# Causal linear attention between two routed top-2 expert feed-forward passes

A Trainium2 kernel in raw Bass, and a series of changes to it. Each change is traced through the code, then its result is given.

The kernel applies a routed feed-forward pass, a causal linear-attention layer and a second routed feed-forward pass to tokens held as tiles of 128 rows in `x`. `NT` is 16: ACT reads `lo_f` up to column 29 of `KT = TOPK * NT`, `T` is a power of two, and `banks[:, 2 + c, :]` must stay within eight banks. The expert passes walk `NS` slots through rings of three buffers: SP loads weights, Pool gathers and scatters rows, PE multiplies, and ACT and DVE move results out of PSUM. Attention uses two buffers for most operands, PE runs `attn(i)` while it projects tile i + 2, and a running `state` carries the earlier tiles. Each engine has its own program, and only semaphore counts order one engine against another.

## The inputs

The reference program's inputs, by name, type and shape:

~~~text
L0_attn_x: float32 [1, 2048, 128]
L0_attn_mask: bool [256, 256]
L0_attn_Wq: float32 [128, 128]
L0_attn_bq: float32 [128]
L0_attn_Wk: float32 [128, 128]
L0_attn_bk: float32 [128]
L0_attn_Wv: float32 [128, 128]
L0_attn_bv: float32 [128]
L0_attn_Wo: float32 [128, 128]
L0_attn_bo: float32 [128]
L0_ffn_Wg: float32 [128, 8]
L0_ffn_W1: float32 [8, 128, 512]
L0_ffn_b1: float32 [8, 512]
L0_ffn_W2: float32 [8, 512, 128]
L0_ffn_b2: float32 [8, 128]
~~~

## The kernel

This version passes the check below. Parts that the changes do not touch are left out, as marked.

~~~python
from contextlib import ExitStack
import concourse.bass as bass
from concourse import mybir
F32 = mybir.dt.float32
F32R = mybir.dt.float32r
BF16 = mybir.dt.bfloat16
I32 = mybir.dt.int32
U32 = mybir.dt.uint32
ALU = mybir.AluOpType
ACT = mybir.ActivationFunctionType
AX = mybir.AxisListType
P = 128
RING = 3
def at_least(eng, sem, value):
    if isinstance(value, int) and value <= 0:
        return
    eng.wait_ge(sem, value)
def macaron_kernel(nc, x_d, Wa, ba, Wg, W1b, W2, b2, out_d):
    T, D = x_d.shape[1], x_d.shape[2]
    E, DF = W2.shape[0], W2.shape[1]
    H, DH = 16, D // 16
    NT = T // P
    FC = DF // P
    TOPK = 2
    NS = (TOPK * T + E * (P - 1)) // P
    QD = 3 * D
    VE = DH + 1
    LN_EPS, ATT_EPS = 1e-5, 1e-6
    CH = 4
    WARM_COUNTS, WARM_HOTS, WARM_INVERSE, WARM_EXPERTS, WARM_ATTENTION, WARM_PROJECT = 8, 4, 4, 8, 9, 4
    NC = NT // CH
    KT = TOPK * NT
    HOTS = ((0, 8), (8, 16), (16, 20))
    ACT_Q, POOL_Q = 20, 30
    assert D == P and NS % RING == 0 and T & (T - 1) == 0
    with ExitStack() as ctx:
        def sb(name, shape, dt=F32):
            return ctx.enter_context(nc.sbuf_tensor(name, shape, dt))
        def sem(name):
            return ctx.enter_context(nc.semaphore(name))
        banks = ctx.enter_context(nc.psum_tensor("banks", [P, 8, 512], F32))
# ... lines 42 to 128 left out
        xg = sb("xg", [P, RING, P])
        xgT = sb("xgT", [P, RING, P])
        h_pre = sb("h_pre", [P, RING, DF])
        h_act = sb("h_act", [P, RING, DF])
        y_tile = sb("y_tile", [P, RING, P])
        y_back = sb("y_back", [P, TOPK, NT, P])
        xn_ring = sb("xn_ring", [P, 2, P])
        xa = sb("xa", [P, 2, P])
        xaT = sb("xaT", [P, 2, P])
        neg = sb("neg", [P, 2, 2 * P])
        expo = sb("expo", [P, 2, 2 * P])
        qk = sb("qk", [P, 2, 2 * P])
        vx = sb("vx", [P, 2, VE, H])
        qT = sb("qT", [P, 2, P])
        kv = sb("kv", [P, 2, DH, P])
        state = sb("state", [P, H * VE])
        prod = sb("prod", [P, VE * P])
        local = sb("local", [P, VE, H])
        nd = sb("nd", [P, VE, H])
        den = sb("den", [P, H])
        rden = sb("rden", [P, H])
        merged = sb("merged", [P, 2, P])
        mT = sb("mT", [P, 2, P])
        xn_rows = [nc.dram_tensor(f"xn_rows{f}", [T, D], F32).ap() for f in range(2)]
        y_rows = [nc.dram_tensor(f"y_rows{f}", [TOPK * T + NS * P, D], F32).ap() for f in range(2)]
# ... lines 154 to 176 left out
        gathered = [sem(f"gathered{r}") for r in range(RING)]
        scattered = [sem(f"scattered{r}") for r in range(RING)]
        xg_ps, xg_sb, h_ps, h_biased, h_gelu = map(sem, ("xg_ps", "xg_sb", "h_ps", "h_biased", "h_gelu"))
        y_ps, y_sb = map(sem, ("y_ps", "y_sb"))
        y_loaded = [[sem(f"y_loaded{k}_{c}") for c in range(NC)] for k in range(TOPK)]
        xa_sb, xa_ps, xaT_sb, qkv_ps = map(sem, ("xa_sb", "xa_ps", "xaT_sb", "qkv_ps"))
        neg_sb, exp_sb, v_sb, phi_sb = map(sem, ("neg_sb", "exp_sb", "v_sb", "phi_sb"))
        qT_ps, qT_sb, kv_sb, prefix_ps = map(sem, ("qT_ps", "qT_sb", "kv_sb", "prefix_ps"))
        state_ps, state_sb = map(sem, ("state_ps", "state_sb"))
        prod_sb, local_sb, nd_sb, den_sb, rden_sb = map(sem, ("prod_sb", "local_sb", "nd_sb", "den_sb", "rden_sb"))
        merged_sb, m_ps, mT_sb, proj_ps, x_attn = map(sem, ("merged_sb", "m_ps", "mT_sb", "proj_ps", "x_attn"))
        x_final, out_stored = sem("x_final"), sem("out_stored")
        spare_ready = sem("spare_ready")
        xg_bank = banks[:, 0, 0:P]
        def y_bank(r): return banks[:, 5 + r, 0:P]
        def h_bank(r): return banks[:, 2 + r, :]
        w_allT_bank = banks[:, 1, 0:P]
        def xnT_bank(c): return banks[:, 2 + c, :]
        PARTS = (((0, NT // 2), (NT // 2, NT)), ((0, NT - 2), (NT - 2, NT)))
        def logit_bank(f, k):
            bank, first = (((6, 0), (0, 0)), ((3, H * VE), (0, 0)))[f][k]
            return banks[:, bank, first:first + NT * E]
        def parts_done(f, k):
            return len(PARTS[0]) * f + k + 1
# ... lines 201 to 206 left out
        def xn_tail_bank(t): return banks[:, (1, 2, 4, 5)[t % 4], 0:P]
# ... lines 208 to 210 left out
        def slots(eng, body):
            for r in range(RING):
                body(r, r)
            with eng.Fori(1, NS // RING - 1) as j:
                for r in range(RING):
                    body(j * RING + r, r)
            for r in range(RING):
                body(NS - RING + r, r)
        block = ctx.enter_context(nc.Block())
        @block.sync
        def _(sp):
            x_v = x_d[0].rearrange("(t p) d -> p t d", p=P)
            for c in range(NC):
                sp.dma_start(x[:, c * CH:(c + 1) * CH, :], x_v[:, c * CH:(c + 1) * CH, :]).then_inc(x_in[c], 16)
            sp.dma_start(wg[:, :], Wg).then_inc(wg_in, 16)
            sp.dma_start(w2[:, :].rearrange("p (e n) -> p e n", n=P),
                         W2.rearrange("e (c p) d -> p (e c) d", p=P)).then_inc(w2_in, 16)
            sp.dma_start(w_attn[:, :], Wa).then_inc(attn_in, 16)
            sp.dma_start(bias[:, :], ba).then_inc(attn_in, 16)
            for t in range(NT):
                sp.dma_start(b2_rep[t * E:(t + 1) * E, :], b2).then_inc(b2_in, 16)
            for f in range(2):
                if f == 0:
                    rows = xn_rows[0].rearrange("(t p) d -> p t d", p=P)
                    for c in range(NC):
                        sp.wait_ge(xn_ready, CH * (c + 1))
                        sp.dma_start(rows[:, c * CH:(c + 1) * CH, :], xn[:, c * CH:(c + 1) * CH, :]).then_inc(xn_stored, 16)
                else:
                    rows = xn_rows[1].rearrange("(t p) d -> t p d", p=P)
                    for t in range(NT):
                        sp.wait_ge(xn_ready, NT + t + 1)
                        sp.wait_ge(xn_stored, 16 * (NC + t))
                        sp.dma_start(rows[t], xn_ring[:, t % 2, :]).then_inc(xn_stored, 16)
                sp.wait_ge(experts_ready, f + 1)
                base = NS * f
                def stage(i, r):
                    e = sp.value_load(expert_i[0:1, bass.ds(i, 1)], min_val=0, max_val=E - 1)
                    at_least(sp, h_ps, base + i - RING + 1)
                    at_least(sp, h_biased, base + i - RING + 1)
                    sp.dma_start(w1b[:, r, :], W1b[bass.ds(e, 1), :, :].rearrange("a p n -> (a p) n")).then_inc(w1b_in[r], 16)
                slots(sp, stage)
                for r in range(RING):
                    sp.wait_ge(scattered[r], 16 * (NS // RING) * (f + 1))
                back_rows = y_rows[f][0:TOPK * T, :].rearrange("(k t p) d -> k p t d", k=TOPK, p=P)
                for c in range(NC):
                    for k in range(TOPK):
                        sp.dma_start(y_back[:, k, c * CH:(c + 1) * CH, :],
                                     back_rows[k, :, c * CH:(c + 1) * CH, :]).then_inc(y_loaded[k][c], 16)
            out_v = out_d[0].rearrange("(t p) d -> p t d", p=P)
            for c in range(NC):
                sp.wait_ge(x_final, CH * (c + 1))
                sp.dma_start(out_v[:, c * CH:(c + 1) * CH, :], x[:, c * CH:(c + 1) * CH, :]).then_inc(out_stored, 16)
            sp.wait_ge(out_stored, 16 * NC)
        @block.gpsimd
        def _(pool):
# ... lines 266 to 269 left out
            g.memset(before[:, :, :], 1.0).then_inc(const_step, 1)
            g.memset(head_mask[:, :, :], 1.0).then_inc(const_step, 1)
            pool.wait_ge(const_step, 5)
            g.affine_select(out=ident[:, :], in_=ident[:, :], compare_op=ALU.not_equal, fill=1.0, base=0,
                            pattern=[[-1, P]], channel_multiplier=1).then_inc(consts, 1)
# ... lines 275 to 288 left out
            g.affine_select(out=head_mask[:, :, :], in_=head_mask[:, :, :], compare_op=ALU.is_ge, fill=0.0, base=0,
                            pattern=[[0, VE], [-DH, H]], channel_multiplier=1).then_inc(const_step, 1)
            pool.wait_ge(const_step, 6)
            g.affine_select(out=head_mask[:, :, :], in_=head_mask[:, :, :], compare_op=ALU.is_ge, fill=0.0,
                            base=DH - 1, pattern=[[0, VE], [DH, H]], channel_multiplier=-1).then_inc(consts, 1)
            g.memset(tile_mask[:, :], 1.0).then_inc(const_step, 1)
            pool.wait_ge(const_step, 7)
            g.affine_select(out=tile_mask[:, :], in_=tile_mask[:, :], compare_op=ALU.is_ge, fill=0.0, base=0,
                            pattern=[[-E, NT]], channel_multiplier=1).then_inc(const_step, 1)
            pool.wait_ge(const_step, 8)
            g.affine_select(out=tile_mask[:, :], in_=tile_mask[:, :], compare_op=ALU.is_ge, fill=0.0, base=E - 1,
                            pattern=[[E, NT]], channel_multiplier=-1).then_inc(const_step, 1)
# ... lines 301 to 306 left out
            g.memset(center[:, :], -1.0 / D).then_inc(const_step, 1)
            pool.wait_ge(const_step, 15)
            g.affine_select(out=center[:, :], in_=center[:, :], compare_op=ALU.not_equal, fill=1.0 - 1.0 / D, base=0,
                            pattern=[[-1, P]], channel_multiplier=1).then_inc(center_ready, 1)
            g.memset(vx[:, :, :, :], 1.0).then_inc(consts, 1)
            g.memset(state[:, :], 0.0).then_inc(consts, 1)
            pool.wait_ge(b2_in, 16 * NT)
            g.tensor_tensor(b2_blk[:, :, :], b2_rep[:, :].unsqueeze(1).to_broadcast([P, NT, P]),
                            tile_mask[:, :].unsqueeze(2).to_broadcast([P, NT, P]), ALU.mult).then_inc(b2_blk_ready, 1)
            def ffn_moves(f):
                for a in range(0, KT, KT // 4):
                    pool.wait_ge(hi_ready, 2 * f + 2 * a // KT + 1)
                    b = a + KT // 4
                    g.tensor_tensor(hi_val[:, a:b, 1, :], hi_hot[:, a:b, :],
                                    pair_no[:, a:b].unsqueeze(2).to_broadcast([P, KT // 4, NS]), ALU.mult).then_inc(pair_ready, 1)
                for q in range(POOL_Q, KT):
                    g.tensor_scalar(lo_hot[:, q, :], lane_no[:, :], lo_f[:, q:q + 1], None,
                                    ALU.is_equal).then_inc(pair_ready, 1)
                pool.wait_ge(xn_stored, 16 * (NC + NT * f))
                pool.wait_ge(table_ready, f + 1)
                lag = 7
                for n in range(NS + lag):
                    if n < NS:
                        at_least(pool, xg_ps, NS * f + n - RING + 1)
                        g.indirect_dma_start(
                            out=xg[:, n % RING, :], out_offset=None, in_=xn_rows[f][:, :],
                            in_offset=bass.IndirectOffsetOnAxis(ap=src_row[:, n:n + 1], axis=0),
                        ).then_inc(gathered[n % RING], 16)
                    i = n - lag
                    if i >= 0:
                        pool.wait_ge(y_sb, NS * f + i + 1)
                        g.indirect_dma_start(
                            out=y_rows[f][:, :],
                            out_offset=bass.IndirectOffsetOnAxis(ap=dst_row[:, i:i + 1], axis=0),
                            in_=y_tile[:, i % RING, :], in_offset=None,
                        ).then_inc(scattered[i % RING], 16)
            def reciprocal_root(k, a, b):
                pool.wait_ge(att_var, k + 1)
                g.tensor_tensor(rstd[:, a:b], var[:, a:b], minus_half[:, a:b], ALU.pow).then_inc(att_rstd, 1)
            ffn_moves(0)
            reciprocal_root(0, 0, CH)
            def outer(i):
                r = i % 2
                pool.wait_ge(phi_sb, i + 1)
                pool.wait_ge(v_sb, i + 1)
                at_least(pool, prefix_ps, i - 1)
                k4 = qk[:, r, P:2 * P].rearrange("p (h d) -> p h d", h=H).unsqueeze(1).to_broadcast([P, DH, H, DH])
                v4 = vx[:, r, 0:DH, :].unsqueeze(3).to_broadcast([P, DH, H, DH])
                o4 = kv[:, r, :, :].rearrange("p e (h d) -> p e h d", h=H)
                g.tensor_tensor(o4, k4, v4, ALU.mult).then_inc(kv_sb, 1)
            def ln3_moments(b):
                t = b * CH
                pool.wait_ge(stats_ready, NT + t + CH)
                at_least(pool, ln3_ready, b)
                st = stats[:, t:t + CH, :]
                g.tensor_tensor(halves_3[:, :, :], st[:, :, 1:3], st[:, :, 4:6], ALU.add).then_inc(ln3_step, 1)
                g.tensor_tensor(apart_3[:, :], st[:, :, 1], st[:, :, 4], ALU.subtract).then_inc(ln3_step, 1)
                pool.wait_ge(ln3_step, b * 7 + 2)
                g.tensor_tensor(halves_3[:, :, :], halves_3[:, :, :], halves_scale[:, :, :], ALU.mult).then_inc(ln3_step, 1)
                g.tensor_tensor(apart_quarter_3[:, :], apart_3[:, :], quarter[:, :], ALU.mult).then_inc(ln3_step, 1)
                pool.wait_ge(ln3_step, b * 7 + 4)
                g.tensor_tensor(apart_3[:, :], apart_3[:, :], apart_quarter_3[:, :], ALU.mult).then_inc(ln3_step, 1)
                g.tensor_tensor(var_3[:, :], halves_3[:, :, 1], eps[:, :], ALU.add).then_inc(ln3_step, 1)
                pool.wait_ge(ln3_step, b * 7 + 6)
                g.tensor_tensor(var_3[:, :], var_3[:, :], apart_3[:, :], ALU.add).then_inc(ln3_step, 1)
                pool.wait_ge(ln3_step, b * 7 + 7)
                g.tensor_tensor(rstd_3[:, t:t + CH], var_3[:, :], minus_half[:, 0:CH], ALU.pow).then_inc(ln3_root, 1)
                pool.wait_ge(ln3_root, b + 1)
                g.tensor_tensor(shift_3[:, t:t + CH], halves_3[:, :, 0], rstd_3[:, t:t + CH], ALU.mult).then_inc(ln3_ready, 1)
            def add_bo(j):
                pool.wait_ge(xa_sb, 2 * j + 2)
                x2 = x[:, 2 * j:2 * j + 2, :]
                g.tensor_tensor(x2, x2, w_fold[:, QD:].unsqueeze(1).to_broadcast([P, 2, P]), ALU.add).then_inc(bo_added, 1)
            for i in range(NT):
                outer(i)
                if i == 0:
                    reciprocal_root(1, CH, NT)
                    pool.wait_ge(fold_sb, 2)
                if i % 2 == 0:
                    add_bo(i // 2)
                if i >= CH + 2 and i % CH == 2:
                    ln3_moments(i // CH - 1)
            ln3_moments(NC - 1)
            ffn_moves(1)
        @block.scalar
        def _(act):
            s = nc.scalar
            def ffn(f):
                if f == 0:
                    for half in range(2):
                        act.wait_ge(var_ready, half + 1)
                        cols = slice(half * NT // 2, (half + 1) * NT // 2)
                        s.activation(std[:, cols], var[:, cols], ACT.Sqrt).then_inc(std_ready, 1)
                        for c in range(half * NC // 2, (half + 1) * NC // 2):
                            act.wait_ge(xnT_ps, c + 1)
                            s.copy(xnT[:, c * CH * P:(c + 1) * CH * P], xnT_bank(c)).then_inc(xnT_sb, 1)
                if f == 0:
                    act.wait_ge(fold_ps, 1)
                    s.copy(wg_mid[:, :], banks[:, 1, 0:E]).then_inc(fold_sb, 1)
                    s.copy(w_fold[:, :], banks[:, 7, :]).then_inc(fold_sb, 1)
                act.wait_ge(lo_ready, f + 1)
                for q in range(ACT_Q, POOL_Q):
                    ins = s.activation(off[:, q - ACT_Q, :], lane_no[:, :], ACT.Square, scale=-1.0,
                                       bias=lo_f[:, q:q + 1])
                ins.then_inc(off_ready, 1)
                act.wait_ge(off_ready, f + 1)
                s.activation(lo_hot[:, ACT_Q:POOL_Q, :], off[:, :, :], ACT.Relu, scale=-1.0,
                             bias=tri[:, P - 1:P]).then_inc(act_hot_ready, 1)
                s.activation(warm[:, f, 0:1], tri[:, 0:1], ACT.Exp)
                act.wait_ge(gap_ready, f + 1)
                s.activation(gap_exp[:, :], gap[:, :], ACT.Exp).then_inc(gap_exp_ready, 1)
                s.activation(warm[:, f, 1:2], tri[:, 0:1], ACT.Gelu_apprx_tanh)
                base = NS * f
                def rows(i, r):
                    act.wait_ge(xg_ps, base + i + 1)
                    at_least(act, h_ps, base + i - RING + 1)
                    s.copy(xgT[:, r, :], xg_bank).then_inc(xg_sb, 1)
                def step(i, r, lead=True):
                    if lead:
                        rows(i + 2, (r + 2) % RING)
                    act.wait_ge(h_biased, base + i + 1)
                    at_least(act, y_ps, base + i - RING + 1)
                    s.activation(h_act[:, r, :], h_pre[:, r, :], ACT.Gelu_apprx_tanh).then_inc(h_gelu, 1)
                rows(0, 0)
                rows(1, 1)
                for r in range(RING):
                    step(r, r)
                with act.Fori(1, NS // RING - 1) as j:
                    for r in range(RING):
                        step(j * RING + r, r)
                for r in range(RING):
                    step(NS - RING + r, r, lead=(r + 2 < RING))
                if f == 0:
                    s.activation(warm[:, f, 2:3], tri[:, 0:1], ACT.Exp)
                act.wait_ge(w_allT_ps, f + 1)
                s.copy(w_allT[:, :], w_allT_bank).then_inc(w_allT_sb, 1)
            ffn(0)
            def norm_3(t):
                act.wait_ge(ln3_ready, t // CH + 1)
                if t >= 2:
                    act.wait_ge(xn_stored, 16 * (NC + t - 1))
                s.activation(xn_ring[:, t % 2, :], x[:, t, :], ACT.Identity,
                             bias=shift_3[:, t:t + 1], scale=rstd_3[:, t:t + 1]).then_inc(xn_ready, 1)
            def turned_3(t, bank):
                act.wait_ge(xnT_ps, NC + t + 1)
                s.copy(xnT[:, (t % 2) * P:(t % 2 + 1) * P], bank).then_inc(xnT_sb, 1)
            def norm(i):
                if i == CH:
                    act.wait_ge(shift_ready, 2)
                at_least(act, xa_ps, i - 1)
                s.activation(xa[:, i % 2, :], x[:, i, :], ACT.Identity,
                             bias=shift[:, i:i + 1], scale=rstd[:, i:i + 1]).then_inc(xa_sb, 1)
            def pre(i):
                r = i % 2
                act.wait_ge(xa_ps, i + 1)
                at_least(act, qkv_ps, i - 1)
                s.copy(xaT[:, r, :], xa_bank).then_inc(xaT_sb, 1)
                act.wait_ge(qkv_ps, i + 1)
                at_least(act, exp_sb, i - 1)
                s.activation(neg[:, r, :], qkv_bank[:, 0:2 * P], ACT.Relu, scale=-1.0).then_inc(neg_sb, 1)
                at_least(act, kv_sb, i - 1)
                at_least(act, state_ps, i - 1)
                s.copy(vx[:, r, 0:DH, :], qkv_bank[:, 2 * P:QD].rearrange("p (h d) -> p d h", h=H)).then_inc(v_sb, 1)
                if i >= 4:
                    turned_3(i - 4, xn_bank)
                act.wait_ge(neg_sb, i + 1)
                at_least(act, phi_sb, i - 1)
                s.activation(expo[:, r, :], neg[:, r, :], ACT.Exp, scale=-1.0).then_inc(exp_sb, 1)
            def post(i):
                act.wait_ge(m_ps, i + 1)
                at_least(act, proj_ps, i - 1)
                s.copy(mT[:, i % 2, :], m_bank).then_inc(mT_sb, 1)
            act.wait_ge(consts, 14)
            act.wait_ge(shift_ready, 1)
            norm(0)
            norm(1)
            pre(0)
            pre(1)
            norm(2)
            NORM_LAG = 2 * CH
            for i in range(NT):
                act.wait_ge(qT_ps, i + 1)
                at_least(act, inter_ps, i - 1)
                s.copy(qT[:, i % 2, :], qT_bank).then_inc(qT_sb, 1)
                if i:
                    post(i - 1)
                if i + 2 < NT:
                    pre(i + 2)
                else:
                    turned_3(i - 2, xn_bank)
                if i + 3 < NT:
                    norm(i + 3)
                if i >= NORM_LAG:
                    norm_3(i - NORM_LAG)
            post(NT - 1)
            for t in range(NT - 2, NT):
                turned_3(t, xn_tail_bank(t))
# ... lines 504 to 507 left out
        def _(dve):
            v = nc.vector
            steps = [0]
            def link(ins):
                steps[0] += 1
                ins.then_inc(dve_step, 1)
                dve.wait_ge(dve_step, steps[0])
            def variance(a, b, done):
                me, mo = stats[:, a:b, 1], stats[:, a:b, 4]
                v.tensor_tensor(m_sum[:, a:b], me, mo, ALU.add).then_inc(dve_step, 1)
                v.tensor_tensor(v_sum[:, a:b], stats[:, a:b, 2], stats[:, a:b, 5], ALU.add).then_inc(dve_step, 1)
                steps[0] += 2
                link(v.tensor_tensor(m_dif[:, a:b], me, mo, ALU.subtract))
                v.tensor_scalar(mean[:, a:b], m_sum[:, a:b], 0.5, None, ALU.mult).then_inc(dve_step, 1)
                steps[0] += 1
                link(v.scalar_tensor_tensor(out=v_dif[:, a:b], in0=m_dif[:, a:b], scalar=0.25, in1=m_dif[:, a:b],
                                            op0=ALU.mult, op1=ALU.mult))
                link(v.scalar_tensor_tensor(out=v_dif[:, a:b], in0=v_sum[:, a:b], scalar=1.0 / D, in1=v_dif[:, a:b],
                                            op0=ALU.mult, op1=ALU.add))
                v.tensor_scalar(var[:, a:b], v_dif[:, a:b], LN_EPS, None, ALU.add).then_inc(done, 1)
            def attention_shift(k, a, b):
                dve.wait_ge(att_rstd, k + 1)
                v.scalar_tensor_tensor(out=shift[:, a:b], in0=mean[:, a:b], scalar=-1.0, in1=rstd[:, a:b],
                                       op0=ALU.mult, op1=ALU.mult).then_inc(shift_step, 1)
                dve.wait_ge(shift_step, k + 1)
                v.tensor_scalar(shift[:, a:b], shift[:, a:b], 1.0, None, ALU.add).then_inc(shift_ready, 1)
            def gate_and_route(f):
# ... lines 535 to 615 left out
                else:
                    link(v.tensor_tensor(gap[:, :], top[:, 1, :], top[:, 0, :], ALU.subtract))
                    dve.wait_ge(ln3_ready, NC)
                    v.tensor_tensor(gap[:, :], gap[:, :], rstd_3[:, :], ALU.mult).then_inc(gap_ready, 1)
                dve.wait_ge(gap_exp_ready, f + 1)
                link(v.tensor_scalar(gap_den[:, :], gap_exp[:, :], 1.0, 2.0, ALU.add, ALU.mult))
                link(v.reciprocal(half_w[:, 0, :], gap_den[:, :]))
                link(v.tensor_tensor(half_w[:, 1, :], half_w[:, 0, :], gap_exp[:, :], ALU.mult))
                link(v.tensor_tensor(w_pair[:, :, :, :], is_rank[:, :, :, :],
                                     half_w[:, :, :].unsqueeze(3).to_broadcast([P, TOPK, NT, E]), ALU.mult))
                v.tensor_tensor(w_all[:, :, :], w_pair[:, 0, :, :], w_pair[:, 1, :, :], ALU.add).then_inc(w_all_ready, 1)
            def experts(f):
                base = NS * f
                def hidden(i, r):
                    dve.wait_ge(h_ps, base + i + 1)
                    at_least(dve, h_gelu, base + i - RING + 1)
                    v.tensor_tensor(h_pre[:, r, :].rearrange("p (c n) -> p c n", c=FC),
                                    h_bank(r).rearrange("p (c n) -> p c n", c=FC),
                                    w1b[:, r, DF:DF + FC].unsqueeze(2).to_broadcast([P, FC, P]),
                                    ALU.add).then_inc(h_biased, 1)
                def output(j, r):
                    i = j * RING + r
                    dve.wait_ge(y_ps, base + i + 1)
                    at_least(dve, scattered[r], j * 16 + 16 * (NS // RING) * f)
                    v.tensor_copy(y_tile[:, r, :], y_bank(r)).then_inc(y_sb, 1)
                LAG = 2
                hidden(0, 0)
                hidden(1, 1)
                hidden(2, 2)
                output(0, 0)
                with dve.Fori(1, NS // RING) as j:
                    for r in range(RING):
                        hidden(j * RING + r, r)
                        output(j if r >= LAG else j - 1, (r - LAG) % RING)
                output(NS // RING - 1, RING - 2)
                output(NS // RING - 1, RING - 1)
            def phi(i):
                dve.wait_ge(exp_sb, i + 1)
                at_least(dve, local_sb, i - 1)
                at_least(dve, kv_sb, i - 1)
                at_least(dve, state_ps, i - 1)
                v.scalar_tensor_tensor(out=qk[:, i % 2, :], in0=qkv_bank[:, 0:2 * P], scalar=0.0, in1=expo[:, i % 2, :],
                                       op0=ALU.max, op1=ALU.add).then_inc(phi_sb, 1)
            def combine(f):
                for c in range(NC):
                    dve.wait_ge(b2_ps, NC * f + c + 1)
                    xc = x[:, c * CH:(c + 1) * CH, :].rearrange("p t d -> p (t d)")
                    v.tensor_tensor(xc, banks[:, 2 + c, :], xc, ALU.add).then_inc(b2_added, 1)
                for t in range(NT):
                    if t % CH == 0:
                        dve.wait_ge(y_loaded[0][t // CH], 16 * (f + 1))
                        dve.wait_ge(b2_added, NC * f + t // CH + 1)
                        for u in range(t, t + CH):
                            v.scalar_tensor_tensor(out=x[:, u, :], in0=y_back[:, 0, u, :],
                                                   scalar=half_w[:, 0, u:u + 1], in1=x[:, u, :],
                                                   op0=ALU.mult, op1=ALU.add).then_inc(x_first, 1)
                        dve.wait_ge(y_loaded[1][t // CH], 16 * (f + 1))
                    dve.wait_ge(x_first, NT * f + t + 1)
                    v.scalar_tensor_tensor(out=x[:, t, :], in0=y_back[:, 1, t, :],
                                           scalar=half_w[:, 1, t:t + 1], in1=x[:, t, :],
                                           op0=ALU.mult, op1=ALU.add).then_inc(x_final if f else x_mid, 1)
                    if f == 0 and t:
                        dve.wait_ge(x_mid, t)
                        v.bn_stats(stats[:, t - 1, :], x[:, t - 1, :]).then_inc(stats_ready, 1)
                        if t == CH:
                            dve.wait_ge(stats_ready, CH)
                            variance(0, CH, att_var)
                    if f == 0 and t == NT - 3:
                        phi(0)
                    if f == 0 and t == 2 * CH - 2:
                        attention_shift(0, 0, CH)
                if f == 0:
                    dve.wait_ge(x_mid, NT)
                    v.bn_stats(stats[:, NT - 1, :], x[:, NT - 1, :]).then_inc(stats_ready, 1)
                    dve.wait_ge(stats_ready, NT)
                    variance(CH, NT, att_var)
            v.memset(blank[:, :], 0.0).then_inc(blank_ready, 1)
            def start_half(half):
# ... lines 694 to 703 left out
                for t in range(a, b):
                    v.tensor_scalar(xn[:, t, :], x[:, t, :], mean[:, t:t + 1], rstd[:, t:t + 1],
                                    ALU.subtract, ALU.mult).then_inc(xn_ready, 1)
            start_half(0)
            start_half(1)
# ... lines 709 to 711 left out
            def attend(i):
                r = i % 2
                dve.wait_ge(prefix_ps, i + 1)
                at_least(dve, local_sb, i)
                q4 = qk[:, r, 0:P].unsqueeze(1).unsqueeze(1).to_broadcast([P, 3, VE // 3, P])
                v.tensor_tensor(prod[:, :].rearrange("p (b e n) -> p b e n", b=3, n=P),
                                prefix_bank.rearrange("p b (e n) -> p b e n", n=P), q4, ALU.mult).then_inc(prod_sb, 1)
                dve.wait_ge(prod_sb, i + 1)
                at_least(dve, nd_sb, i)
                v.tensor_reduce(local[:, :, :].rearrange("p e h -> p (e h)"),
                                prod[:, :].rearrange("p (g d) -> p g d", d=DH), AX.X, ALU.add).then_inc(local_sb, 1)
                dve.wait_ge(local_sb, i + 1)
                dve.wait_ge(inter_ps, i + 1)
                v.tensor_tensor(nd[:, :, :].rearrange("p e h -> p (e h)"), inter_bank,
                                local[:, :, :].rearrange("p e h -> p (e h)"), ALU.add).then_inc(nd_sb, 1)
                if i:
                    residual(i - 1)
                dve.wait_ge(nd_sb, i + 1)
                v.tensor_scalar(den[:, :], nd[:, DH, :], ATT_EPS, None, ALU.add).then_inc(den_sb, 1)
                dve.wait_ge(state_ps, i + 1)
                v.tensor_tensor(state[:, :], state_bank, head_mask[:, :, :].rearrange("p e h -> p (e h)"),
                                ALU.mult).then_inc(state_sb, 1)
                dve.wait_ge(den_sb, i + 1)
                v.reciprocal(rden[:, :], den[:, :]).then_inc(rden_sb, 1)
                if i:
                    moments(i - 1)
                dve.wait_ge(rden_sb, i + 1)
                at_least(dve, m_ps, i - 1)
                v.tensor_tensor(merged[:, r, :].rearrange("p (h d) -> p d h", h=H), nd[:, 0:DH, :],
                                rden[:, :].unsqueeze(1).to_broadcast([P, DH, H]), ALU.mult).then_inc(merged_sb, 1)
                if i == 0:
                    attention_shift(1, CH, NT)
            def residual(i):
                dve.wait_ge(bo_added, i // 2 + 1)
                dve.wait_ge(proj_ps, i + 1)
                v.tensor_tensor(x[:, i, :], proj_bank, x[:, i, :], ALU.add).then_inc(x_attn, 1)
            def moments(i):
                dve.wait_ge(x_attn, i + 1)
                v.bn_stats(stats[:, i, :], x[:, i, :]).then_inc(stats_ready, 1)
            for i in range(NT):
                if i + 1 < NT:
                    phi(i + 1)
                attend(i)
            gate_and_route(1)
            experts(1)
            combine(1)
        @block.tensor
        def _(pe):
            mm = nc.tensor.matmul
            def keep_warm(n, bank=6):
                for _ in range(n):
                    mm(banks[:, bank, :], blank[:, 0:P], blank[:, :], start=True, stop=True)
            pe.wait_ge(blank_ready, 1)
            pe.wait_ge(consts, 14)
            def gate():
                def turn(c):
                    for t in range(c * CH, (c + 1) * CH):
                        pe.wait_ge(xn_ready, t + 1)
                        last = pe.transpose(xnT_bank(c)[:, (t % CH) * P:(t % CH + 1) * P], xn[:, t, :], ident[:, :])
                    last.then_inc(xnT_ps, 1)
                def logits(c):
                    pe.wait_ge(xnT_sb, c + 1)
                    k, = (k for k, (a, b) in enumerate(PARTS[0]) if a <= c * CH < b)
                    bank = logit_bank(0, k)
                    for t in range(c * CH, (c + 1) * CH):
                        last = mm(bank[:, t * E:(t + 1) * E], xnT[:, t * P:(t + 1) * P], wg[:, :], start=True, stop=True)
                    if (c + 1) * CH == PARTS[0][k][1]:
                        last.then_inc(logits_ps, 1)
# ... lines 780 to 831 left out
                def hidden(j, r, ahead):
                    i = j * RING + r + ahead
                    q = (r + ahead) % RING
                    fills = j + (r + ahead) // RING + 1
                    pe.wait_ge(w1b_in[q], fills * 16 + 16 * (NS // RING) * f)
                    pe.wait_ge(xg_sb, base + i + 1)
                    at_least(pe, h_biased, base + i - RING + 1)
                    for c in range(FC):
                        last = mm(h_bank(q)[:, c * P:(c + 1) * P], w1b[:, q, c * P:(c + 1) * P], xgT[:, q, :],
                                  start=True, stop=True)
                    last.then_inc(h_ps, 1)
                def output(i, r):
                    col = pe.value_load(expert_w[0:1, bass.ds(i, 1)], min_val=0, max_val=(E - 1) * DF)
                    pe.wait_ge(h_gelu, base + i + 1)
                    at_least(pe, y_sb, base + i - RING + 1)
                    for c in range(FC):
                        last = mm(y_bank(r), h_act[:, r, c * P:(c + 1) * P], w2[:, bass.ds(col + c * P, P)],
                                  start=(c == 0), stop=(c == FC - 1))
                    last.then_inc(y_ps, 1)
                def transposed_rows(j, r, ahead):
                    slot_r = (r + ahead) % RING
                    fills = j + (r + ahead) // RING + 1
                    pe.wait_ge(gathered[slot_r], fills * 16 + 16 * (NS // RING) * f)
                    at_least(pe, xg_sb, base + j * RING + r + ahead)
                    pe.transpose(xg_bank, xg[:, slot_r, :], ident[:, :]).then_inc(xg_ps, 1)
                def step(j, r, last=False):
                    i = j * RING + r
                    if not (last and r + 2 >= RING):
                        transposed_rows(j, r, 2)
                    if not (last and r + 1 >= RING):
                        hidden(j, r, 1)
                    if not (isinstance(i, int) and i == 0):
                        output(i - 1, (r - 1) % RING)
# ... lines 865 to 889 left out
            def turn_3(t, bank):
                pe.wait_ge(x_attn, t + 1)
                at_least(pe, xnT_sb, NC + t)
                pe.transpose(bank, x[:, t, :], ident[:, :]).then_inc(xnT_ps, 1)
            def gate_3(t, part=0, done=False):
                pe.wait_ge(xnT_sb, NC + t + 1)
                last = mm(logit_bank(1, part)[:, t * E:(t + 1) * E], xnT[:, (t % 2) * P:(t % 2 + 1) * P], wg_mid[:, :],
                          start=True, stop=True)
                if done:
                    last.then_inc(logits_ps, 1)
            def turn_x(i):
                pe.wait_ge(xa_sb, i + 1)
                at_least(pe, xaT_sb, i)
                at_least(pe, qT_sb, i - 1)
                pe.transpose(xa_bank, xa[:, i % 2, :], ident[:, :]).then_inc(xa_ps, 1)
            def project(i):
                at_least(pe, phi_sb, i)
                at_least(pe, exp_sb, i)
                if i >= 4:
                    turn_3(i - 4, xn_bank)
                pe.wait_ge(xaT_sb, i + 1)
                mm(qkv_bank, xaT[:, i % 2, :], wqkv, start=True, stop=True).then_inc(qkv_ps, 1)
            def turn_m(i):
                pe.wait_ge(merged_sb, i + 1)
                at_least(pe, x_attn, i)
                pe.transpose(m_bank, merged[:, i % 2, :], ident[:, :]).then_inc(m_ps, 1)
            def out_proj(i):
                pe.wait_ge(mT_sb, i + 1)
                mm(proj_bank, mT[:, i % 2, :], w_attn[:, QD:], start=True, stop=True).then_inc(proj_ps, 1)
            def attn(i):
                r = i % 2
                lead = i + 2 < NT
                pe.wait_ge(phi_sb, i + 1)
                pe.wait_ge(xaT_sb, min(i + 2, NT))
                pe.transpose(qT_bank, qk[:, r, 0:P], ident[:, :]).then_inc(qT_ps, 1)
                pe.wait_ge(kv_sb, i + 1)
                at_least(pe, prod_sb, i)
                n = VE // 3
# ... lines 928 to 930 left out
                mm(prefix_bank[:, 2, 0:2 * P], tri[:, :], kv[:, r, 2 * n:, :].rearrange("p e n -> p (e n)"),
                   start=True, stop=True)
                mm(prefix_bank[:, 2, 2 * P:], tri[:, :], qk[:, r, P:2 * P], start=True, stop=True).then_inc(prefix_ps, 1)
                if i:
                    turn_m(i - 1)
# ... lines 936 to 938 left out
                if i:
                    pe.wait_ge(state_sb, i)
                at_least(pe, nd_sb, i)
                if i >= 3:
                    gate_3(i - 3)
                mm(inter_bank, qT[:, r, :], state[:, :], start=True, stop=True).then_inc(inter_ps, 1)
                if i:
                    out_proj(i - 1)
                if lead:
                    project(i + 2)
                mm(state_bank, qk[:, r, P:2 * P], vx[:, r, :, :].rearrange("p e h -> p (e h)"),
                   start=(i == 0), stop=True, skip_group_check=True).then_inc(state_ps, 1)
                if not lead:
                    pe.wait_ge(phi_sb, NT)
                    turn_3(i - 2, xn_bank)
            pe.wait_ge(x_mid, 1)
            keep_warm(WARM_ATTENTION)
            for i in range(2):
                turn_x(i)
                project(i)
# ... lines 959 to 972 left out
_INS = ['L0_attn_x', 'W_attn', 'b_attn', 'L0_ffn_Wg', 'W1b', 'L0_ffn_W2', 'L0_ffn_b2']
def kernel(**inputs):
# ... lines 975 to 980 left out
    E, D, DF = W1.shape
# ... lines 982 to 985 left out
    for name in _INS:
        a = _np.ascontiguousarray(inputs[name])
        arrays[f"in_{name}"] = a
        args.append(nc.dram_tensor(f"in_{name}", a.shape, _mybir.dt.from_np(a.dtype), kind="ExternalInput").ap())
    shape = inputs['L0_attn_x'].shape
    out = nc.dram_tensor("out_0", shape, _mybir.dt.float32, kind="ExternalOutput").ap()
# ... lines 992 to 995 left out
~~~

## The check

Each version is built for the chip and then run in the instruction-level simulator with its race detector on. The run must end, and the outputs must be finite and agree with the reference within bounds. A version can fail by a data race (a PSUM bank conflict among them), a semaphore race, a deadlock, NaN or inf, wrong values, a read of memory that it has not written, or a refusal by the build. The simulator fills memory that was never written with NaN and refuses most reads of bytes that still belong to an earlier tile.

## Change 1, to the kernel above

This one passes the check and is taken as given; a later change starts from it.

~~~diff
--- before.py
+++ after.py
@@ -180,7 +180,7 @@
         y_ps, y_sb = map(sem, ("y_ps", "y_sb"))
         y_loaded = [[sem(f"y_loaded{k}_{c}") for c in range(NC)] for k in range(TOPK)]
         xa_sb, xa_ps, xaT_sb, qkv_ps = map(sem, ("xa_sb", "xa_ps", "xaT_sb", "qkv_ps"))
-        neg_sb, exp_sb, v_sb, phi_sb = map(sem, ("neg_sb", "exp_sb", "v_sb", "phi_sb"))
+        neg_sb, exp_sb, v_sb, phi_sb, relu_sb = map(sem, ("neg_sb", "exp_sb", "v_sb", "phi_sb", "relu_sb"))
         qT_ps, qT_sb, kv_sb, prefix_ps = map(sem, ("qT_ps", "qT_sb", "kv_sb", "prefix_ps"))
         state_ps, state_sb = map(sem, ("state_ps", "state_sb"))
         prod_sb, local_sb, nd_sb, den_sb, rden_sb = map(sem, ("prod_sb", "local_sb", "nd_sb", "den_sb", "rden_sb"))
~~~

## Change 2, to the kernel above

~~~diff
--- before.py
+++ after.py
@@ -132,7 +132,6 @@
         h_act = sb("h_act", [P, RING, DF])
         y_tile = sb("y_tile", [P, RING, P])
         y_back = sb("y_back", [P, TOPK, NT, P])
-        xn_ring = sb("xn_ring", [P, 2, P])
         xa = sb("xa", [P, 2, P])
         xaT = sb("xaT", [P, 2, P])
         neg = sb("neg", [P, 2, 2 * P])
@@ -236,11 +235,10 @@
                         sp.wait_ge(xn_ready, CH * (c + 1))
                         sp.dma_start(rows[:, c * CH:(c + 1) * CH, :], xn[:, c * CH:(c + 1) * CH, :]).then_inc(xn_stored, 16)
                 else:
-                    rows = xn_rows[1].rearrange("(t p) d -> t p d", p=P)
-                    for t in range(NT):
-                        sp.wait_ge(xn_ready, NT + t + 1)
-                        sp.wait_ge(xn_stored, 16 * (NC + t))
-                        sp.dma_start(rows[t], xn_ring[:, t % 2, :]).then_inc(xn_stored, 16)
+                    rows = xn_rows[1].rearrange("(t p) d -> p t d", p=P)
+                    for c in range(NC):
+                        sp.wait_ge(xn_ready, NT + CH * (c + 1))
+                        sp.dma_start(rows[:, c * CH:(c + 1) * CH, :], xn[:, c * CH:(c + 1) * CH, :]).then_inc(xn_stored, 16)
                 sp.wait_ge(experts_ready, f + 1)
                 base = NS * f
                 def stage(i, r):
@@ -322,7 +320,7 @@
                 for q in range(POOL_Q, KT):
                     g.tensor_scalar(lo_hot[:, q, :], lane_no[:, :], lo_f[:, q:q + 1], None,
                                     ALU.is_equal).then_inc(pair_ready, 1)
-                pool.wait_ge(xn_stored, 16 * (NC + NT * f))
+                pool.wait_ge(xn_stored, 16 * NC * (f + 1))
                 pool.wait_ge(table_ready, f + 1)
                 lag = 7
                 for n in range(NS + lag):
@@ -369,6 +367,8 @@
                 g.tensor_tensor(var_3[:, :], halves_3[:, :, 1], eps[:, :], ALU.add).then_inc(ln3_step, 1)
                 pool.wait_ge(ln3_step, b * 7 + 6)
                 g.tensor_tensor(var_3[:, :], var_3[:, :], apart_3[:, :], ALU.add).then_inc(ln3_step, 1)
+            def ln3_roots(b):
+                t = b * CH
                 pool.wait_ge(ln3_step, b * 7 + 7)
                 g.tensor_tensor(rstd_3[:, t:t + CH], var_3[:, :], minus_half[:, 0:CH], ALU.pow).then_inc(ln3_root, 1)
                 pool.wait_ge(ln3_root, b + 1)
@@ -384,9 +384,13 @@
                     pool.wait_ge(fold_sb, 2)
                 if i % 2 == 0:
                     add_bo(i // 2)
-                if i >= CH + 2 and i % CH == 2:
+                if i > CH and i % CH == 3:
                     ln3_moments(i // CH - 1)
+                if i > 2 * CH and i % CH == 1:
+                    ln3_roots(i // CH - 2)
+            ln3_roots(NC - 2)
             ln3_moments(NC - 1)
+            ln3_roots(NC - 1)
             ffn_moves(1)
         @block.scalar
         def _(act):
@@ -443,9 +447,7 @@
             ffn(0)
             def norm_3(t):
                 act.wait_ge(ln3_ready, t // CH + 1)
-                if t >= 2:
-                    act.wait_ge(xn_stored, 16 * (NC + t - 1))
-                s.activation(xn_ring[:, t % 2, :], x[:, t, :], ACT.Identity,
+                s.activation(xn[:, t, :], x[:, t, :], ACT.Identity,
                              bias=shift_3[:, t:t + 1], scale=rstd_3[:, t:t + 1]).then_inc(xn_ready, 1)
             def turned_3(t, bank):
                 act.wait_ge(xnT_ps, NC + t + 1)
@@ -483,7 +485,7 @@
             pre(0)
             pre(1)
             norm(2)
-            NORM_LAG = 2 * CH
+            NORM_LAG = 2 * CH + 3
             for i in range(NT):
                 act.wait_ge(qT_ps, i + 1)
                 at_least(act, inter_ps, i - 1)
~~~

The change drops xn_ring, has norm_3 write xn with stores by block of CH tiles, splits ln3_roots out of ln3_moments, and raises NORM_LAG by three. Two things are to be checked: whether var_3 and halves_3 keep block b until ln3_roots(b) has read them, and whether every earlier reader of xn has finished when norm_3 overwrites it.

`ln3_moments(b)` has `at_least(pool, ln3_ready, b)` before its first instruction and adds seven to `ln3_step`. `ln3_roots(b)` waits for `b * 7 + 7`, reads `var_3` in the `pow`, waits for `ln3_root`, and reads `halves_3` in the instruction that raises `ln3_ready`. Pool's order is moments 0 at i = 7, roots 0 at 9, moments 1 at 11, roots 1 at 13, moments 2 at 15, then roots 2, moments 3, roots 3. Each block's roots come before the next block's moments, and the `ln3_ready` wait shows that their reads are complete.

In the first pass `xn` is read by SP's four stores and by PE's `turn`. `ffn_moves(0)` holds Pool until `xn_stored` is 64, before Pool can raise `ln3_ready`, on which `norm_3` waits. ACT itself waited for `xnT_ps` 4 in `ffn(0)`. Both readers have therefore finished. `norm_3(4)` at i = 15 needs `ln3_ready` 2, which Pool gives at i = 13. Eight stores of 16 match `16 * NC * (f + 1)`, 128 for f = 1.

Verdict: it passes the check.

Result: the version passed the check.

## Change 3, on top of change 2

~~~diff
--- before.py
+++ after.py
@@ -377,6 +377,11 @@
                 pool.wait_ge(xa_sb, 2 * j + 2)
                 x2 = x[:, 2 * j:2 * j + 2, :]
                 g.tensor_tensor(x2, x2, w_fold[:, QD:].unsqueeze(1).to_broadcast([P, 2, P]), ALU.add).then_inc(bo_added, 1)
+            def own_heads(i):
+                pool.wait_ge(state_ps, i + 1)
+                pool.wait_ge(inter_ps, i + 1)
+                g.tensor_tensor(state[:, :], state_bank, head_mask[:, :, :].rearrange("p e h -> p (e h)"),
+                                ALU.mult).then_inc(state_sb, 1)
             for i in range(NT):
                 outer(i)
                 if i == 0:
@@ -730,9 +735,6 @@
                     residual(i - 1)
                 dve.wait_ge(nd_sb, i + 1)
                 v.tensor_scalar(den[:, :], nd[:, DH, :], ATT_EPS, None, ALU.add).then_inc(den_sb, 1)
-                dve.wait_ge(state_ps, i + 1)
-                v.tensor_tensor(state[:, :], state_bank, head_mask[:, :, :].rearrange("p e h -> p (e h)"),
-                                ALU.mult).then_inc(state_sb, 1)
                 dve.wait_ge(den_sb, i + 1)
                 v.reciprocal(rden[:, :], den[:, :]).then_inc(rden_sb, 1)
                 if i:
~~~

The change defines own_heads on the Pool engine to mask state_bank into state, and removes the masking instruction from attend on the Vector engine. Two things are to be checked: whether state is written and state_sb incremented once for each tile that attn waits on, and whether every instruction that reads state_bank is issued on an engine with access to PSUM.

In the version it starts from, `attend` multiplied `state_bank` by `head_mask` and raised `state_sb` once for each tile. That instruction now stands only in the body of `own_heads`. The Pool code below the definition calls `outer`, `reciprocal_root`, `add_bo`, `ln3_moments`, `ln3_roots` and `ffn_moves(1)`, so the body issues nothing and `state_sb` stays at 0. `attn(0)` skips the wait under `if i:`. `attn(1)` meets `pe.wait_ge(state_sb, i)`, needs 1, and PE stops there.

The other engines follow. The matmul into `inter_bank` for tile 1 lies behind that wait, so `inter_ps` stays 1 and `attend(1)` waits for 2. DVE never reaches `phi(3)`, so `outer(3)` waits for `phi_sb` 4. `project(3)` is also behind PE's wait, so `pre(3)` waits for `qkv_ps` 4.

`state_bank` is a matmul output and lies in PSUM, which the Trainium skill's PSUM page says GpSimd cannot access. The body of `own_heads` holds that second fault, but it is never issued, so the missing increment is met first.

Verdict: it deadlocks.

Result: the version deadlocked.

~~~text
DeadlockException: Deadlock detected!
simulate(): machine quiescent with 6 timeline(s) still parked — deadlock:
  The program has branches, so an instruction said to be still to come may never run.
  Core 0: PE is stuck at I-3610 (EventSemaphore, just before kernel.py:948): state_sb (Sem192) is 0 and must be >= 1. Nothing found on this core adds to it.
  Core 0: DVE is stuck at I-2281 (TensorTensor, kernel.py:732): inter_ps (Sem149) is 1 and must be >= 2. PE I-3611 (Matmult, kernel.py:948) would add 1, but comes 1 instruction after I-3610, where PE is stuck; 14 more instructions would add to it.
  Core 0: SP is stuck at I-264 (DMACopy, kernel.py:241): xn_ready (Sem132) is 16 and must be >= 20. ACT I-1685 (Activation, kernel.py:455) would add 1, but comes 147 instructions after I-1454, where ACT is stuck; 15 more instructions would add to it.
[cut]
~~~

## Change 4, on top of change 2

~~~diff
--- before.py
+++ after.py
@@ -141,6 +141,7 @@
         qT = sb("qT", [P, 2, P])
         kv = sb("kv", [P, 2, DH, P])
         state = sb("state", [P, H * VE])
+        state_raw = sb("state_raw", [P, H * VE])
         prod = sb("prod", [P, VE * P])
         local = sb("local", [P, VE, H])
         nd = sb("nd", [P, VE, H])
@@ -181,7 +182,7 @@
         xa_sb, xa_ps, xaT_sb, qkv_ps = map(sem, ("xa_sb", "xa_ps", "xaT_sb", "qkv_ps"))
         neg_sb, exp_sb, v_sb, phi_sb = map(sem, ("neg_sb", "exp_sb", "v_sb", "phi_sb"))
         qT_ps, qT_sb, kv_sb, prefix_ps = map(sem, ("qT_ps", "qT_sb", "kv_sb", "prefix_ps"))
-        state_ps, state_sb = map(sem, ("state_ps", "state_sb"))
+        state_ps, state_sb, raw_sb = map(sem, ("state_ps", "state_sb", "raw_sb"))
         prod_sb, local_sb, nd_sb, den_sb, rden_sb = map(sem, ("prod_sb", "local_sb", "nd_sb", "den_sb", "rden_sb"))
         merged_sb, m_ps, mT_sb, proj_ps, x_attn = map(sem, ("merged_sb", "m_ps", "mT_sb", "proj_ps", "x_attn"))
         x_final, out_stored = sem("x_final"), sem("out_stored")
@@ -377,6 +378,11 @@
                 pool.wait_ge(xa_sb, 2 * j + 2)
                 x2 = x[:, 2 * j:2 * j + 2, :]
                 g.tensor_tensor(x2, x2, w_fold[:, QD:].unsqueeze(1).to_broadcast([P, 2, P]), ALU.add).then_inc(bo_added, 1)
+            def own_heads(i):
+                pool.wait_ge(raw_sb, i + 1)
+                pool.wait_ge(inter_ps, i + 1)
+                g.tensor_tensor(state[:, :], state_raw[:, :], head_mask[:, :, :].rearrange("p e h -> p (e h)"),
+                                ALU.mult).then_inc(state_sb, 1)
             for i in range(NT):
                 outer(i)
                 if i == 0:
@@ -388,6 +394,8 @@
                     ln3_moments(i // CH - 1)
                 if i > 2 * CH and i % CH == 1:
                     ln3_roots(i // CH - 2)
+                if 0 < i:
+                    own_heads(i - 1)
             ln3_roots(NC - 2)
             ln3_moments(NC - 1)
             ln3_roots(NC - 1)
@@ -496,6 +504,10 @@
                     pre(i + 2)
                 else:
                     turned_3(i - 2, xn_bank)
+                if i + 1 < NT:
+                    act.wait_ge(state_ps, i + 1)
+                    at_least(act, state_sb, i)
+                    s.copy(state_raw[:, :], state_bank).then_inc(raw_sb, 1)
                 if i + 3 < NT:
                     norm(i + 3)
                 if i >= NORM_LAG:
@@ -730,9 +742,6 @@
                     residual(i - 1)
                 dve.wait_ge(nd_sb, i + 1)
                 v.tensor_scalar(den[:, :], nd[:, DH, :], ATT_EPS, None, ALU.add).then_inc(den_sb, 1)
-                dve.wait_ge(state_ps, i + 1)
-                v.tensor_tensor(state[:, :], state_bank, head_mask[:, :, :].rearrange("p e h -> p (e h)"),
-                                ALU.mult).then_inc(state_sb, 1)
                 dve.wait_ge(den_sb, i + 1)
                 v.reciprocal(rden[:, :], den[:, :]).then_inc(rden_sb, 1)
                 if i:
@@ -948,8 +957,9 @@
                     out_proj(i - 1)
                 if lead:
                     project(i + 2)
-                mm(state_bank, qk[:, r, P:2 * P], vx[:, r, :, :].rearrange("p e h -> p (e h)"),
-                   start=(i == 0), stop=True, skip_group_check=True).then_inc(state_ps, 1)
+                if i + 1 < NT:
+                    mm(state_bank, qk[:, r, P:2 * P], vx[:, r, :, :].rearrange("p e h -> p (e h)"),
+                       start=(i == 0), stop=True, skip_group_check=True).then_inc(state_ps, 1)
                 if not lead:
                     pe.wait_ge(phi_sb, NT)
                     turn_3(i - 2, xn_bank)
~~~

The change replaces attend's masking of state_bank by a ScalarE copy into state_raw and a Pool multiply in own_heads, and skips the last tile's state matmul. Two things are to be checked: whether the waits among state_ps, raw_sb, inter_ps and state_sb form no cycle across the engines' program orders, and whether no remaining wait needs more than NT - 1 increments of state_ps.

`attn(i + 1)` waits for `state_sb` i + 1, which `own_heads(i)` raises in Pool's iteration i + 1. `own_heads(i)` needs `inter_ps` i + 1 from `attn(i)` and `raw_sb` i + 1. ACT raises the latter in iteration i, after `pre(i + 2)`, whose `qkv_ps` comes from `project(i + 2)` in `attn(i)`; at i = 14 it follows `turned_3(12)` instead, fed by `turn_3(12)` in the same `attn(14)`. The copy needs `state_ps` i + 1, from the same `attn(i)`, and `state_sb` i, from `own_heads(i - 1)`. `outer(i + 1)`, ahead on Pool, needs `phi(i + 1)`, which DVE runs before `attend(i)`. Every dependence leads to `attn(i)` or earlier, so no circle closes. The same waits keep `state` until `inter_ps` i + 1, `state_raw` until its product, and `state_bank` until its copy.

The state matmul runs for tiles 0 to 14 and gives `state_ps` 15. The copy asks for at most 15, and `pre` and `phi` ask for at most 14. The wait in `attend` that reached 16 is removed. `raw_sb` and `state_sb` also reach 15, and `attn(15)` asks for `state_sb` 15.

Verdict: it passes the check.

Result: the version passed the check.

## Change 5, on top of change 1

~~~diff
--- before.py
+++ after.py
@@ -347,6 +347,9 @@
             reciprocal_root(0, 0, CH)
             def outer(i):
                 r = i % 2
+                pool.wait_ge(relu_sb, i + 1)
+                pool.wait_ge(exp_sb, i + 1)
+                g.tensor_tensor(qk[:, r, :], qk[:, r, :], expo[:, r, :], ALU.add).then_inc(phi_sb, 1)
                 pool.wait_ge(phi_sb, i + 1)
                 pool.wait_ge(v_sb, i + 1)
                 at_least(pool, prefix_ps, i - 1)
@@ -467,11 +470,13 @@
                 at_least(act, kv_sb, i - 1)
                 at_least(act, state_ps, i - 1)
                 s.copy(vx[:, r, 0:DH, :], qkv_bank[:, 2 * P:QD].rearrange("p (h d) -> p d h", h=H)).then_inc(v_sb, 1)
-                if i >= 4:
-                    turned_3(i - 4, xn_bank)
+                at_least(act, prod_sb, i - 1)
+                s.activation(qk[:, r, :], qkv_bank[:, 0:2 * P], ACT.Relu).then_inc(relu_sb, 1)
                 act.wait_ge(neg_sb, i + 1)
                 at_least(act, phi_sb, i - 1)
                 s.activation(expo[:, r, :], neg[:, r, :], ACT.Exp, scale=-1.0).then_inc(exp_sb, 1)
+                if i >= 4:
+                    turned_3(i - 4, xn_bank)
             def post(i):
                 act.wait_ge(m_ps, i + 1)
                 at_least(act, proj_ps, i - 1)
@@ -649,13 +654,6 @@
                         output(j if r >= LAG else j - 1, (r - LAG) % RING)
                 output(NS // RING - 1, RING - 2)
                 output(NS // RING - 1, RING - 1)
-            def phi(i):
-                dve.wait_ge(exp_sb, i + 1)
-                at_least(dve, local_sb, i - 1)
-                at_least(dve, kv_sb, i - 1)
-                at_least(dve, state_ps, i - 1)
-                v.scalar_tensor_tensor(out=qk[:, i % 2, :], in0=qkv_bank[:, 0:2 * P], scalar=0.0, in1=expo[:, i % 2, :],
-                                       op0=ALU.max, op1=ALU.add).then_inc(phi_sb, 1)
             def combine(f):
                 for c in range(NC):
                     dve.wait_ge(b2_ps, NC * f + c + 1)
@@ -680,8 +678,6 @@
                         if t == CH:
                             dve.wait_ge(stats_ready, CH)
                             variance(0, CH, att_var)
-                    if f == 0 and t == NT - 3:
-                        phi(0)
                     if f == 0 and t == 2 * CH - 2:
                         attention_shift(0, 0, CH)
                 if f == 0:
@@ -749,8 +745,6 @@
                 dve.wait_ge(x_attn, i + 1)
                 v.bn_stats(stats[:, i, :], x[:, i, :]).then_inc(stats_ready, 1)
             for i in range(NT):
-                if i + 1 < NT:
-                    phi(i + 1)
                 attend(i)
             gate_and_route(1)
             experts(1)
@@ -903,8 +897,7 @@
                 at_least(pe, qT_sb, i - 1)
                 pe.transpose(xa_bank, xa[:, i % 2, :], ident[:, :]).then_inc(xa_ps, 1)
             def project(i):
-                at_least(pe, phi_sb, i)
-                at_least(pe, exp_sb, i)
+                at_least(pe, relu_sb, i)
                 if i >= 4:
                     turn_3(i - 4, xn_bank)
                 pe.wait_ge(xaT_sb, i + 1)
@@ -949,7 +942,7 @@
                 mm(state_bank, qk[:, r, P:2 * P], vx[:, r, :, :].rearrange("p e h -> p (e h)"),
                    start=(i == 0), stop=True, skip_group_check=True).then_inc(state_ps, 1)
                 if not lead:
-                    pe.wait_ge(phi_sb, NT)
+                    pe.wait_ge(relu_sb, NT)
                     turn_3(i - 2, xn_bank)
             pe.wait_ge(x_mid, 1)
             keep_warm(WARM_ATTENTION)
~~~

The change replaces the Vector engine's phi by a ScalarE Relu into qk and an in-place Pool add of expo, and moves turned_3 to the end of pre. Two things are to be checked: whether all readers of qk's slot for tile i - 2 have finished when the Relu writes it, and whether relu_sb alone covers every read of qkv_bank before project rewrites it.

The Relu in `pre(i)` writes the slot of `qk` that tile i - 2 used. That tile is read by Pool's in-place add and its product, by DVE's `prod` multiply, and on PE by the `qT_bank` transpose, the prefix matmul and the state matmul. ACT has waited for `kv_sb`, `prod_sb` and `state_ps`, each at i - 1. The state matmul is the last of the PE readers, and the Trainium skill's tensor engine page says matmuls complete in program order, so `state_ps` covers all three. These counts come from tile i - 2 and need nothing from this Relu. Pool's add waits for `relu_sb` and `exp_sb` i + 1, and `outer` waits for `phi_sb` before reading the sum.

`qkv_bank` is read by three ACT instructions, into `neg`, `vx` and `qk`; DVE's read went with `phi`. The PSUM page gives ScalarE a strict FIFO queue, and `relu_sb` sits on the last of the three, so `relu_sb` i covers tile i - 1. `turned_3(i - 4)` follows, and the next project's `turn_3(i - 3)` waits for its `xnT_sb` count.

Verdict: it passes the check.

Result: the version passed the check.

## Change 6, on top of change 5

~~~diff
--- before.py
+++ after.py
@@ -897,7 +897,8 @@
                 at_least(pe, qT_sb, i - 1)
                 pe.transpose(xa_bank, xa[:, i % 2, :], ident[:, :]).then_inc(xa_ps, 1)
             def project(i):
-                at_least(pe, relu_sb, i)
+                at_least(pe, phi_sb, i)
+                at_least(pe, exp_sb, i)
                 if i >= 4:
                     turn_3(i - 4, xn_bank)
                 pe.wait_ge(xaT_sb, i + 1)
@@ -942,7 +943,7 @@
                 mm(state_bank, qk[:, r, P:2 * P], vx[:, r, :, :].rearrange("p e h -> p (e h)"),
                    start=(i == 0), stop=True, skip_group_check=True).then_inc(state_ps, 1)
                 if not lead:
-                    pe.wait_ge(relu_sb, NT)
+                    pe.wait_ge(phi_sb, NT)
                     turn_3(i - 2, xn_bank)
             pe.wait_ge(x_mid, 1)
             keep_warm(WARM_ATTENTION)
~~~

The change has project wait for phi_sb and exp_sb instead of relu_sb, and has the tail of attn wait for phi_sb instead of relu_sb. Two things are to be checked: whether outer can reach each awaited phi_sb count without needing a later tensor-engine instruction, and whether phi_sb and exp_sb together cover every read of qkv_bank before project overwrites it.

`project(i)` runs in `attn(i - 2)` and now needs `phi_sb` i, from the add in `outer(i - 1)`. The add stands ahead of that call's `prefix_ps` wait and needs `relu_sb` i and `exp_sb` i from `pre(i - 1)`. That call waits for `qkv_ps` i from `project(i - 1)` and for `kv_sb`, `state_ps` and `prod_sb` at i - 2, all of tile i - 3. `attn(i - 2)` has passed `kv_sb` i - 1, so Pool is beyond the product of `outer(i - 2)`. An `ln3_moments` in that Pool iteration needs `moments(i - 5)`, in `attend(i - 4)`, and an `add_bo` there needs `xa_sb` i from `norm(i - 1)`, which ACT issues before `pre(i - 1)`. For `project(1)`, `pre(0)` needs `turn_x(0)` and `project(0)` from PE, both already issued. At the tail, `attn(14)` awaits 16 from `outer(15)`, fed by `pre(15)` in ACT's iteration 13. None of this lies behind PE's waits.

The reads of `qkv_bank` for tile i - 1 are ACT's instructions into `neg`, `vx` and `qk`. The Relu into `qk` is last of the three on a strict FIFO queue, and the add waited for its `relu_sb` i. `phi_sb` i therefore implies all three reads, and the Exp behind `exp_sb` reads `neg`, not the bank.

Verdict: it passes the check.

Result: the version passed the check.

## Change 7, on top of change 4

~~~diff
--- before.py
+++ after.py
@@ -694,8 +694,6 @@
                         if t == CH:
                             dve.wait_ge(stats_ready, CH)
                             variance(0, CH, att_var)
-                    if f == 0 and t == NT - 3:
-                        phi(0)
                     if f == 0 and t == 2 * CH - 2:
                         attention_shift(0, 0, CH)
                 if f == 0:
@@ -742,6 +740,9 @@
                     residual(i - 1)
                 dve.wait_ge(nd_sb, i + 1)
                 v.tensor_scalar(den[:, :], nd[:, DH, :], ATT_EPS, None, ALU.add).then_inc(den_sb, 1)
+                dve.wait_ge(state_ps, i + 1)
+                v.tensor_tensor(state[:, :], state_bank, head_mask[:, :, :].rearrange("p e h -> p (e h)"),
+                                ALU.mult).then_inc(state_sb, 1)
                 dve.wait_ge(den_sb, i + 1)
                 v.reciprocal(rden[:, :], den[:, :]).then_inc(rden_sb, 1)
                 if i:
~~~

The change removes the call phi(0) from combine and puts the masked write of state from state_bank back into attend. Two things are to be checked: whether qk is written and phi_sb incremented for every tile, tile 0 included, and whether state's writers in attend and own_heads are ordered, with state_ps and state_sb matching the counts their waiters expect.

`phi_sb` is raised in `phi`, on DVE. With `phi(0)` gone from `combine`, DVE's first call is `phi(1)`, ahead of `attend(0)` in the loop, and `phi_sb` is still 0. `phi(1)` opens with `dve.wait_ge(exp_sb, i + 1)`, a wait for 2. `pre(0)` supplies the first count. The second comes from the Exp in `pre(1)`, which stands behind `act.wait_ge(qkv_ps, i + 1)`, a wait for 2. `project(0)` gives `qkv_ps` 1. `project(1)` would give 2, but it opens with `at_least(pe, phi_sb, i)`, a wait for 1. So PE waits for DVE, DVE for ACT and ACT for PE, before any `attn` starts.

The second place holds further faults. `attend` on DVE and `own_heads` on Pool both write `state` and both raise `state_sb`, with no wait between the two writers. `attend(15)` would ask for `state_ps` 16, while the state matmul runs only for tiles 0 to 14. Both lie in the attention loop, beyond `project(1)`, so the circle over `phi_sb` is met first.

Verdict: it deadlocks.

Result: the version deadlocked.

~~~text
DeadlockException: Deadlock detected!
simulate(): machine quiescent with 13 timeline(s) still parked — deadlock:
  Core 0: PE waits for DVE, DVE waits for ACT, ACT waits for PE.
  The program has branches, so an instruction said to be still to come may never run.
  Core 0: PE is stuck at I-3691 (EventSemaphore, just before kernel.py:923): phi_sb (Sem186) is 0 and must be >= 1. DVE I-2337 (TensorScalarPtr, kernel.py:671) would add 1, but DVE is stuck at it; 14 more instructions would add to it.
  Core 0: DVE is stuck at I-2337 (TensorScalarPtr, kernel.py:671): exp_sb (Sem184) is 1 and must be >= 2. ACT I-1472 (Activation, kernel.py:484) would add 1, but comes 2 instructions after I-1469, where ACT is stuck; 1
~~~

## Change 8, on top of change 5

~~~diff
--- before.py
+++ after.py
@@ -897,7 +897,8 @@
                 at_least(pe, qT_sb, i - 1)
                 pe.transpose(xa_bank, xa[:, i % 2, :], ident[:, :]).then_inc(xa_ps, 1)
             def project(i):
-                at_least(pe, relu_sb, i)
+                at_least(pe, phi_sb, i)
+                at_least(pe, exp_sb, i)
                 if i >= 4:
                     turn_3(i - 4, xn_bank)
                 pe.wait_ge(xaT_sb, i + 1)
~~~

The change replaces project's wait on relu_sb by waits on phi_sb and exp_sb, leaving the tail of attn on relu_sb. Two things are to be checked: whether Pool can raise phi_sb to i before project(i) without needing tensor-engine work queued behind that wait, and whether phi_sb and exp_sb imply that all ScalarE reads of qkv_bank for tile i - 1 have finished.

Take `project(8)`, issued in `attn(6)`. It needs `phi_sb` 8, from the add in `outer(7)`, which precedes that call's `prefix_ps` wait. `attn(6)` has already passed `kv_sb` 7, so Pool is beyond the product of `outer(6)`. The rest of Pool's iteration 6 is `add_bo(3)`, needing `xa_sb` 8 from `norm(7)` in ACT's iteration 4, and `ln3_moments(0)`, needing `moments(3)` in `attend(4)`. The add's `relu_sb` 8 and `exp_sb` 8 come from `pre(7)` in ACT's iteration 5, which uses `project(7)` from `attn(5)` and the counts `kv_sb`, `state_ps` and `prod_sb` 6. Nothing needs PE at or beyond `project(8)`, and the other tiles from 2 on keep these distances; in Pool's iteration 0, `reciprocal_root(1, CH, NT)` needs `att_var` 2, from DVE's `combine(0)`. `project(1)` needs `outer(0)` and `pre(0)`, fed by `turn_x(0)` and `project(0)`, and the first copy of `pre(1)`, fed by `turn_x(1)`.

For tile i - 1, ACT reads `qkv_bank` into `neg`, then `vx`, then `qk`. The add waited for `relu_sb` i, raised by the last of the three on a strict FIFO queue, so `phi_sb` i covers every read. The tail still waits for `relu_sb` 16, which `pre(15)` raises in ACT's iteration 13 from `project(15)` in `attn(13)`.

Verdict: it passes the check.

Result: the version passed the check.
